# A change to a kernel

A Trainium2 kernel in raw Bass. Each change is traced through the code before it is run; then its result is given, and at the end why.

## The inputs

From the reference program:

~~~python
kernel_name = 'mk_prb_d1_jaxref_r8_c2b5ee'
~~~

The reference program's inputs, by name, type and shape:

~~~text
L0_attn_x: float32 [16, 256, 128]
L0_attn_Wq: float32 [128, 128]
L0_attn_bq: float32 [128]
L0_attn_Wk: float32 [128, 128]
L0_attn_bk: float32 [128]
L0_attn_Wv: float32 [128, 128]
L0_attn_bv: float32 [128]
L0_attn_Wq2: float32 [128, 128]
L0_attn_bq2: float32 [128]
L0_attn_Wk2: float32 [128, 128]
L0_attn_bk2: float32 [128]
L0_attn_Wv2: float32 [128, 128]
L0_attn_bv2: float32 [128]
L0_attn_Wo: float32 [128, 128]
L0_attn_bo: float32 [128]
L0_attn_gamma: float32 [128]
L0_attn_beta: float32 [128]
L0_ffn_wg: float32 [64, 128]
L0_ffn_shared_w1: float32 [768, 128]
L0_ffn_shared_w2: float32 [128, 384]
L0_ffn_expert_w1: float32 [64, 768, 128]
L0_ffn_expert_w2: float32 [64, 128, 384]
~~~

## The kernel

This version passes the check below. Parts that the changes do not touch are left out, as marked.

~~~python
import concourse.bass as bass
from concourse import mybir
from contextlib import ExitStack
def since(count):
    return max(count, 0) if isinstance(count, int) else count
def moments(eng, s, t, mean, var, step, k, eps, done):
    ALU = mybir.AluOpType
    t0, t1, t2 = t[:, 0, :], t[:, 1, :], t[:, 2, :]
    eng.tensor_tensor(t0, s[:, :, 1], s[:, :, 4], ALU.add).then_inc(step, 1)
    eng.tensor_tensor(t1, s[:, :, 1], s[:, :, 4], ALU.subtract).then_inc(step, 1)
    eng.tensor_tensor(t2, s[:, :, 2], s[:, :, 5], ALU.add).then_inc(step, 1)
    eng.wait_ge(step, k + 3)
    eng.tensor_scalar(mean, t0, 0.5, None, ALU.mult).then_inc(step, 1)
    eng.scalar_tensor_tensor(t1, t1, 0.25, t1, ALU.mult, ALU.mult).then_inc(step, 1)
    eng.wait_ge(step, k + 5)
    eng.scalar_tensor_tensor(t2, t2, 1.0 / 128, t1, ALU.mult, ALU.add).then_inc(step, 1)
    eng.wait_ge(step, k + 6)
    eng.tensor_scalar(var, t2, eps, None, ALU.add).then_inc(done, 1)
def block_kernel(nc, x, wqT, wkT, wvT, wq2, wk2, wv2, wo, bq, bk, bv, bq2, bk2, bv2, bo, gamma, beta,
                 wgT, shared_w, expert_w, ident_d, upper_d, before_d, slot_d, cols_d, block4_d, jrow_d,
                 earlier_d, head_d, out):
    fp32, fp16, bf16, i32 = mybir.dt.float32, mybir.dt.float16, mybir.dt.bfloat16, mybir.dt.int32
    ALU, ACT, AX = mybir.AluOpType, mybir.ActivationFunctionType, mybir.AxisListType
    P = 128
    B, L, D = x.shape
    T = B * L
    NT = T // P
    TB = L // P
    E = wgT.shape[1]
    M = 4
    NG = E // M
    CAP, TOPK = 160, 8
    REST = CAP - P
    FC = expert_w.shape[2] // P // 3
    ROW = D + E
    H, DH = 16, D // 16
    NGP = NG + 2
    EPS_LN, EPS_ATT, EPS_QK = 1e-5, 1e-3, 1e-6
    F32_EPS = 1.1920929e-07
    NC_X = 4
    TC = NT // NC_X
    assert NG == B and M * NT == P and P + REST == CAP
    ctx = ExitStack()
    with ctx:
        def sb(name, shape, dt=fp32):
            return ctx.enter_context(nc.sbuf_tensor(name, shape, dt))
        def sem(name):
            return ctx.enter_context(nc.semaphore(name))
        def dram(name, shape, dt=fp32):
            return nc.dram_tensor(name, shape, dt, kind="Internal").ap()
        xng = dram("xng", [T + P, ROW])
        cum_d = dram("cum_d", [E, NT, P], fp16)
        acc = dram("acc", [T + P, D])
        ident = sb("ident", [P, P])
        upper_f, upper = sb("upper_f", [P, P]), sb("upper", [P, P], bf16)
        before_f, before = sb("before_f", [P, P]), sb("before", [P, P], fp16)
        slot_f, slot = sb("slot_f", [P, CAP]), sb("slot", [P, CAP], fp16)
        cols = sb("cols", [P, 8])
        block4 = sb("block4", [P, M])
        jrow = sb("jrow", [P, M + 1])
        earlier, head = sb("earlier", [P, P]), sb("head", [P, P])
        ones, half = sb("ones", [P, P]), sb("half", [P, 8])
# ... lines 63 to 97 left out
        ohr = sb("ohr", [P, M, REST], fp16)
        thr, cnt, tok, hit = (sb(n, [P, M + 1]) for n in ("thr", "cnt", "tok", "hit"))
        le = sb("le", [P, M + 1, P], fp16)
        v_all = sb("v_all", [P, NGP, M + 1])
        idx_all = sb("idx_all", [P, NGP, M + 1], i32)
        idx_g, idx_s = sb("idx_g", [P, M + 1], i32), sb("idx_s", [P, M + 1], i32)
        gath = sb("gath", [P, M + 1, ROW])
        ew = [sb(f"ew{m}", [P, 9 * P]) for m in range(M)]
        xe = sb("xe", [P, M, CAP])
        si, ac = sb("si", [P, 2, FC, CAP]), sb("ac", [P, 2, FC, CAP])
        wr_t, wrest = sb("wr_t", [P, M]), sb("wrest", [P, 1])
        ys = sb("ys", [P, M + 2, D])
        vrep, eq, dup_t = sb("vrep", [P, P]), sb("eq", [P, P]), sb("dup_t", [P, P])
        dup, first, vr = sb("dup", [P, 1]), sb("first", [P, 1]), sb("vr", [P, 1])
        u1, eu, f = (sb(n, [P, TB, 2 * D]) for n in ("u1", "eu", "f"))
        vT = sb("vT", [P, L])
        S_s, qk = sb("S_s", [P, D]), sb("qk", [P, TB, D])
# ... lines 115 to 118 left out
        bank = [ctx.enter_context(nc.psum_tensor(f"bank{i}", [P, 512], fp32)) for i in range(8)]
# ... lines 120 to 134 left out
        gate_c, wt_c, gw_ready, wrest_c = sem("gate_c"), sem("wt_c"), sem("gw_ready"), sem("wrest_c")
        h2_ready = sem("h2_ready")
        waited, waited_sp = sem("waited"), sem("waited_sp")
        gw_out = [sem(f"gw_out{s}") for s in range(2)]
        cump_ready, cum_ready = sem("cump_ready"), sem("cum_ready")
        cum_out = [sem(f"cum_out{s}") for s in range(2)]
        cum_in, tab_zero, cntf_done = sem("cum_in"), sem("tab_zero"), sem("cntf_done")
        base_mm, base_done, jb_done = sem("base_mm"), sem("base_done"), sem("jb_done")
        oh_ready, tab_mm, tab_step, idx_ready = (sem(n) for n in ("oh_ready", "tab_mm", "tab_step", "idx_ready"))
        idxg_c, idxs_c = sem("idxg_copied"), sem("idxs_copied")
        g_in = [sem(f"gathered{m}") for m in range(M + 1)]
        w_in = [sem(f"expert_in{m}") for m in range(M)]
        s_shw = sem("shared_in")
        xeP, xe_done, wrest_done = sem("xe_psum"), sem("xe_done"), sem("wrest_done")
        h_ready, si_ready, ac_ready, y_ready, y_used = (sem(n) for n in
            ("h_ready", "silu_ready", "act_ready", "y_ready", "y_used"))
        ys_ready, s_sc = sem("ys_ready"), [sem(f"scattered{m}") for m in range(M + 1)]
        vrep_ready, vrepT_ready, eq_step, idxs_ready, sum_mm, ysum_ready = (sem(n) for n in
            ("vrep_ready", "vrepT_ready", "eq_step", "idxrest_ready", "sum_mm", "ysum_ready"))
# ... lines 154 to 167 left out
        Y, R, X, A = (bank[3], bank[4]), bank[5], bank[6], bank[7]
        UNITS = M
        NCONST, NATT_IN, NZERO = 9, 17, 7
        ORDER_G = (M, 0, 1, 2, 3)
        def hview(u, which, n):
            return bank[(2 * u + 1 - which) % 3][:, 0:FC * n].rearrange("p (c n) -> p c n", c=FC)
# ... lines 174 to 210 left out
            def store_residual(a):
                sp.wait_ge(res_step, 5 * a + 5)
                sp.sem_inc(waited_sp, 1)
                sp.dma_start(res_st[a, :, :, :], x_sb[:, bass.ds(TB * a, TB), :]).then_inc(res_out, 16)
# ... lines 215 to 228 left out
            def loads(g):
                for m in range(M):
                    sp.wait_ge(y_ready, UNITS * g + 1 + m)
                    sp.sem_inc(waited_sp, 1)
                    sp.dma_start(ew[m][:, :], expert_w[M * g + M + m, :, :]).then_inc(w_in[m], 16)
# ... lines 234 to 237 left out
        def _(pool):
# ... lines 239 to 258 left out
            def attention_rstd(a):
                pool.wait_ge(v2_ready, a + 1)
                pool.tensor_tensor(m2[:, 5, :], m2[:, 4, :], half[:, 0:TB], ALU.pow).then_inc(r2_ready, 1)
# ... lines 262 to 277 left out
                pool.wait_ge(gw_out[s], 16 * B // 2)
            pool.wait_ge(zero_out, 16 * NZERO)
            added_to = (out, acc)
            def gather(g, m):
                pool.wait_ge(idx_ready, g + 1)
                pool.wait_ge(g_in[m], 16 * g)
                pool.sem_inc(waited, 1)
                pool.tensor_copy(idx_g[:, m:m + 1], idx_all[:, g, m:m + 1]).then_inc(idxg_c, 1)
                pool.wait_ge(idxg_c, (M + 1) * g + ORDER_G.index(m) + 1)
                pool.sem_inc(waited, 1)
                pool.indirect_dma_start(out=gath[:, m, :], out_offset=None, in_=xng,
                                        in_offset=bass.IndirectOffsetOnAxis(ap=idx_g[:, m:m + 1], axis=0)
                                        ).then_inc(g_in[m], 16)
            def scatter(g, m):
                prev = {0: 4, 1: 3, 2: 0, 3: 1, 4: 2}[m]
                pool.wait_ge(s_sc[prev], 16 * (g + (1 if prev < m else 0)))
                pool.wait_ge(s_sc[m], 16 * g)
                if m < M:
                    pool.sem_inc(waited, 1)
                    pool.tensor_copy(idx_s[:, m:m + 1], idx_all[:, g, m:m + 1]).then_inc(idxs_c, 1)
                    pool.wait_ge(idxs_c, M * g + m + 1)
                    pool.wait_ge(ys_ready, (M + 1) * g + m + 1)
                    src = ys[:, m, :]
                else:
                    pool.wait_ge(idxs_ready, g + 1)
                    pool.wait_ge(ysum_ready, g + 1)
                    src = ys[:, M + 1, :]
                pool.sem_inc(waited, 1)
                pool.indirect_dma_start(out=added_to[m % 2], out_offset=bass.IndirectOffsetOnAxis(ap=idx_s[:, m:m + 1], axis=0),
                                        in_=src, in_offset=None, compute_op=ALU.add).then_inc(s_sc[m], 16)
            def group(g, last):
                if not last:
                    pool.wait_ge(wrest_done, g + 1)
                    pool.wait_ge(xeP, (M + 1) * g + 2)
                    gather(g + 1, M)
                for m in range(M):
                    scatter(g, m)
                    if not last:
                        gather(g + 1, m)
                scatter(g, M)
            for m in ORDER_G:
                gather(0, m)
            pool.wait_ge(res_out, 16 * B)
            group(0, False)
            with pool.Fori(1, NG - 1) as g:
                group(g, False)
            group(NG - 1, True)
            for m in range(M + 1):
                pool.wait_ge(s_sc[m], 16 * NG)
            pool.dma_start(out[0:T, :].rearrange("(p r) d -> p (r d)", p=P), acc[0:T, :].rearrange("(p r) d -> p (r d)", p=P),
                           max_dma_last_dim=4096, accum_op=ALU.add).then_inc(out_sem, 16)
            pool.wait_ge(out_sem, 16)
        @block.scalar
        def _(act):
# ... lines 332 to 336 left out
            act.dma_start(out[T:T + P, :], zeros[:, 0:D]).then_inc(zero_out, 16)
            act.dma_start(xng[T:T + P, :], zeros[:, 0:ROW]).then_inc(zero_out, 16)
            def shared_silu(a, k):
                act.wait_ge(sh_h2, 2 * a + k + 1)
                act.activation(si[:, k, :, 0:P], hview(k, 1, P), ACT.Silu).then_inc(sh_si, 1)
            def step(b, s, attend):
                a = None if not attend else b - 1 if b is not None else B - 1
# ... lines 344 to 362 left out
                if b is not None:
                    act.wait_ge(cump_ready, b + 1)
                    act.wait_ge(cum_out[s], 16 * ((b - s) // 2 if isinstance(b, int) else ring_i))
                    act.activation(cum[:, s, :, :], RT[0:E, 0:L].rearrange("e (j t) -> e j t", j=TB),
                                   ACT.Copy).then_inc(cum_ready, 1)
                if attend:
                    act.wait_ge(oTp_ready, a + 1)
                    act.wait_ge(z_ready, a)
                    act.activation(oT_s[:, :], A1[:, 0:L], ACT.Copy).then_inc(oT_done, 1)
            step(0, 0, False)
            step(1, 1, True)
# ... lines 374 to 377 left out
            def silu(g, u):
                act.wait_ge(h2_ready, UNITS * g + u + 1)
                act.activation(si[:, u % 2, :, :], hview(u, 1, CAP), ACT.Silu).then_inc(si_ready, 1)
            def xe_copy(g, k):
                act.wait_ge(xeP, (M + 1) * g + max(k, 1) + 1)
                if k == 0:
                    act.wait_ge(h_ready, UNITS * g)
                    act.activation(xe[:, :, P:CAP], X[:, 0:P].rearrange("p (m r) -> p m r", m=M),
                                   ACT.Copy).then_inc(xe_done, 1)
                else:
                    r = 1 if k == 1 else 0
                    act.activation(xe[:, k - 1, 0:P], X[:, r * P:(r + 1) * P], ACT.Copy).then_inc(xe_done, 1)
            def group(g):
                xe_copy(g, 0)
                xe_copy(g, 1)
                silu(g, 0)
                xe_copy(g, 2)
                silu(g, 1)
                xe_copy(g, 3)
                silu(g, 2)
                xe_copy(g, 4)
                silu(g, 3)
            group(0)
            with act.Fori(1, NG) as g:
                group(g)
        @block.vector
        def _(dve):
            dve.memset(ones[:, :], 1.0).then_inc(set_done, 1)
            dve.memset(zeros[:, :], 0.0).then_inc(zdone, 1)
            for c in range(NC_X):
# ... lines 408 to 428 left out
            def shared_act(a, k):
                dve.wait_ge(sh_si, 2 * a + k + 1)
                dve.wait_ge(sh_h, 2 * a + k + 1)
                dve.wait_ge(sh_y, 2 * a)
                dve.tensor_tensor(ac[:, k, :, 0:P], si[:, k, :, 0:P], hview(k, 0, P), ALU.mult).then_inc(sh_ac, 1)
            def finish_scale(a):
                dve.wait_ge(v2_ready, a + 1)
                for j in range(TB):
                    dve.scalar_tensor_tensor(yg[:, j, :], y[:, j, :], m2[:, 3, j:j + 1], gamma_b[:, :], ALU.subtract, ALU.mult).then_inc(res_step, 1)
            def finish_rstd(a):
                dve.wait_ge(res_step, 5 * a + 2)
                dve.wait_ge(r2_ready, a + 1)
                for j in range(TB):
                    dve.tensor_scalar(yg[:, j, :], yg[:, j, :], m2[:, 5, j:j + 1], None, ALU.mult).then_inc(res_step, 1)
            def finish_add(a):
                xg = x_sb[:, bass.ds(TB * a, TB), :]
                dve.wait_ge(res_step, 5 * a + 4)
                dve.wait_ge(y_used, a + 1)
                dve.tensor_tensor(xg, xg, yg[:, :, :], ALU.add).then_inc(res_step, 1)
# ... lines 448 to 548 left out
            dve.wait_ge(base_mm, 1)
            dve.tensor_copy(base[:, :], bank[5][:, 0:NGP]).then_inc(base_done, 1)
            dve.wait_ge(cntf_done, 1)
            dve.tensor_tensor(nxt[:, :], bank[5][:, 0:NGP], cnt_f[:, :], ALU.add).then_inc(base_done, 1)
            dve.wait_ge(base_done, 2)
            for m in range(M):
                dve.tensor_scalar(jb[:, :, m, 1], base[:, :], block4[:, m:m + 1], None, ALU.mult).then_inc(jb_done, 1)
            dve.tensor_copy(jb[:, :, M, 1], base[:, :]).then_inc(jb_done, 1)
            dve.tensor_copy(jb[:, :, :, 0], jrow[:, :].unsqueeze(1).to_broadcast([P, NGP, M + 1])).then_inc(jb_done, 1)
            def table_hot(q):
                dve.wait_ge(tab_mm, q)
                dve.tensor_scalar(ge[:, :], slot[:, :], base[:, bass.ds(q, 1)], None, ALU.is_ge).then_inc(oh_ready, 1)
                dve.wait_ge(oh_ready, 3 * q + 1)
                dve.scalar_tensor_tensor(oh[:, :], slot[:, :], nxt[:, bass.ds(q, 1)], ge[:, :], ALU.is_lt, ALU.mult).then_inc(oh_ready, 1)
                dve.wait_ge(oh_ready, 3 * q + 2)
                dve.tensor_tensor(ohr[:, :, :], oh[:, P:CAP].unsqueeze(1).to_broadcast([P, M, REST]),
                                  block4[:, :].unsqueeze(2).to_broadcast([P, M, REST]), ALU.mult).then_inc(oh_ready, 1)
            def table_tokens(q):
                N = 8
                small = X[:, P:P + 10].rearrange("p (k a) -> p k a", a=2)
                dve.wait_ge(tab_mm, q + 1)
                dve.wait_ge(idx_ready, q)
                dve.tensor_tensor(thr[:, :], cols[:, 0:M + 1], small[:, :, 1], ALU.subtract).then_inc(tab_step, 1)
                dve.wait_ge(tab_step, N * q + 1)
                dve.tensor_tensor(le[:, 0:M, :], A[:, :].rearrange("p (m t) -> p m t", m=M),
                                  thr[:, 0:M].unsqueeze(2).to_broadcast([P, M, P]), ALU.is_le).then_inc(tab_step, 1)
                dve.tensor_scalar(le[:, M, :], X[:, 0:P], thr[:, M:M + 1], None, ALU.is_le).then_inc(tab_step, 1)
                dve.tensor_scalar(hit[:, :], small[:, :, 0], 0.0, None, ALU.is_gt).then_inc(tab_step, 1)
                dve.wait_ge(tab_step, N * q + 4)
                dve.tensor_reduce(cnt[:, :], le[:, :, :], AX.X, ALU.add).then_inc(tab_step, 1)
                dve.wait_ge(tab_step, N * q + 5)
                dve.scalar_tensor_tensor(tok[:, :], small[:, :, 0], float(P), cnt[:, :], ALU.mult, ALU.add).then_inc(tab_step, 1)
                dve.wait_ge(tab_step, N * q + 6)
                dve.scalar_tensor_tensor(tok[:, :], tok[:, :], cols[:, 6:7], hit[:, :], ALU.subtract, ALU.mult).then_inc(tab_step, 1)
                dve.wait_ge(tab_step, N * q + 7)
                dve.tensor_scalar(v_all[:, q, :], tok[:, :], cols[:, 5:6], None, ALU.add).then_inc(tab_step, 1)
                dve.wait_ge(tab_step, N * q + 8)
                dve.tensor_copy(idx_all[:, q, :], v_all[:, q, :]).then_inc(idx_ready, 1)
            def act_mul(g, u):
                dve.wait_ge(si_ready, UNITS * g + u + 1)
                dve.wait_ge(h_ready, UNITS * g + u + 1)
                dve.wait_ge(y_ready, UNITS * g + max(u - 1, 0))
                dve.tensor_tensor(ac[:, u % 2, :, :], si[:, u % 2, :, :], hview(u, 0, CAP), ALU.mult).then_inc(ac_ready, 1)
            def y_copy(g, m):
                dve.wait_ge(y_ready, UNITS * g + 1 + m)
                dve.wait_ge(s_sc[m], 16 * g)
                r = m % 2
                dve.tensor_scalar(ys[:, m, :], Y[r][:, 0:P], gath[:, m, bass.ds(D + M * g + m, 1)],
                                  None, ALU.mult).then_inc(ys_ready, 1)
            def group(g):
                dve.wait_ge(idx_ready, g + 1)
                dve.tensor_scalar(vrep[:, :], ones[:, :], v_all[:, g, M:M + 1], None, ALU.mult).then_inc(vrep_ready, 1)
                dve.wait_ge(g_in[M], 16 * g + 16)
                dve.tensor_tensor(wr_t[:, :], gath[:, M, bass.ds(D + M * g, M)], block4[:, :], ALU.mult).then_inc(wrest_c, 1)
                dve.wait_ge(wrest_c, g + 1)
                dve.tensor_reduce(wrest[:, :], wr_t[:, :], AX.X, ALU.add).then_inc(wrest_done, 1)
                dve.wait_ge(vrepT_ready, g + 1)
                dve.wait_ge(sum_mm, g)
                dve.tensor_scalar(eq[:, :], R[:, 0:P], v_all[:, g, M:M + 1], None, ALU.is_equal).then_inc(eq_step, 1)
                table_hot(g + 2)
                act_mul(g, 0)
                dve.wait_ge(eq_step, 5 * g + 1)
                dve.tensor_tensor(dup_t[:, :], eq[:, :], earlier[:, :], ALU.mult).then_inc(eq_step, 1)
                dve.wait_ge(eq_step, 5 * g + 2)
                dve.tensor_reduce(dup[:, :], dup_t[:, :], AX.X, ALU.add).then_inc(eq_step, 1)
                dve.wait_ge(eq_step, 5 * g + 3)
                dve.tensor_scalar(first[:, :], dup[:, :], 0.5, None, ALU.is_lt).then_inc(eq_step, 1)
                act_mul(g, 1)
                y_copy(g, 0)
                dve.wait_ge(eq_step, 5 * g + 4)
                dve.scalar_tensor_tensor(vr[:, :], v_all[:, g, M:M + 1], cols[:, 5:6], first[:, :], ALU.subtract, ALU.mult).then_inc(eq_step, 1)
                act_mul(g, 2)
                y_copy(g, 1)
                dve.wait_ge(eq_step, 5 * g + 5)
                dve.wait_ge(s_sc[M], 16 * g)
                dve.tensor_scalar(idx_s[:, M:M + 1], vr[:, :], cols[:, 5:6], None, ALU.add).then_inc(idxs_ready, 1)
                act_mul(g, 3)
                y_copy(g, 2)
                table_tokens(g + 2)
                y_copy(g, 3)
                dve.wait_ge(wrest_done, g + 1)
                dve.tensor_scalar(ys[:, M, :], R[:, 0:P], wrest[:, 0:1], None, ALU.mult).then_inc(ys_ready, 1)
                dve.wait_ge(sum_mm, g + 1)
                dve.wait_ge(s_sc[M], 16 * g)
                dve.tensor_copy(ys[:, M + 1, :], R[:, 0:P]).then_inc(ysum_ready, 1)
            for q in range(2):
                table_hot(q)
                dve.wait_ge(jb_done, M + 2)
                table_tokens(q)
            group(0)
            with dve.Fori(1, NG) as g:
                group(g)
        @block.tensor
        def _(pe):
            pe.wait_ge(s_w, 16 * NATT_IN)
# ... lines 644 to 650 left out
            def shared_up(a, k, sa):
                for half_ in (1, 0):
                    pe.wait_ge(sh_ac, 2 * a)
                    pe.wait_ge(sh_si, 2 * a + (k if half_ == 0 else 0))
                    for c in range(FC):
                        w = shw[:, (half_ * FC + c) * P:(half_ * FC + c + 1) * P]
                        last = pe.matmul(hview(k, half_, P)[:, c, :], w, xT[:, sa, k * P:(k + 1) * P], start=True, stop=True)
                    last.then_inc(sh_h2 if half_ else sh_h, 1)
            def shared_down(a, k):
                pe.wait_ge(sh_ac, 2 * a + k + 1)
                pe.wait_ge(y_used, a)
                for c in range(FC):
                    last = pe.matmul(YS[:, k * P:(k + 1) * P], ac[:, k, c, 0:P], shw[:, (2 * FC + c) * P:(2 * FC + c + 1) * P],
                                     start=(c == 0), stop=(c == FC - 1))
                last.then_inc(sh_y, 1)
# ... lines 666 to 725 left out
            pe.wait_ge(cum_in, 16 * 2 * M)
            pe.matmul(bank[5][:, 0:NGP], before[:, :], cumL[:, :, P - 1], start=True, stop=True).then_inc(base_mm, 1)
            def table(q):
                pe.wait_ge(oh_ready, 3 * q + 3)
                pe.matmul(A[:, :], oh[:, 0:P], cumR[:, q, :, :].rearrange("p m t -> p (m t)"), start=True, stop=True)
                pe.matmul(X[:, P:P + 8], oh[:, 0:P], jb[:, q, 0:M, :].rearrange("p m a -> p (m a)"), start=True, stop=True)
                pe.matmul(X[:, 0:P], ohr[:, :, :].rearrange("p m r -> p (m r)"), cumL[:, q, :], start=True, stop=True)
                pe.matmul(X[:, P + 8:P + 10], ohr[:, :, :].rearrange("p m r -> p (m r)"), jb[:, q, M, :], start=True, stop=True).then_inc(tab_mm, 1)
            def up(g, u):
                pe.wait_ge(ac_ready, UNITS * g + max(u - 1, 0))
                pe.wait_ge(xe_done, (M + 1) * g + u + 2)
                pe.wait_ge(w_in[u], 16 * g + 16)
                for half_ in (1, 0):
                    if half_ == 0:
                        pe.wait_ge(si_ready, UNITS * g + u)
                    for c in range(FC):
                        k = half_ * FC + c
                        last = pe.matmul(hview(u, half_, CAP)[:, c, :], ew[u][:, k * P:(k + 1) * P], xe[:, u, :], start=True, stop=True)
                    last.then_inc(h2_ready if half_ else h_ready, 1)
            def down(g, m):
                r = m % 2
                pe.wait_ge(ac_ready, UNITS * g + m + 1)
                pe.wait_ge(ys_ready, (M + 1) * g + max(m - 1, 0))
                for c in range(FC):
                    pe.matmul(Y[r][:, 0:P], ac[:, r, c, 0:P], ew[m][:, (6 + c) * P:(7 + c) * P],
                              start=(c == 0), stop=(c == FC - 1))
                pe.wait_ge(eq_step, 5 * g + 1)
                for c in range(FC):
                    last = pe.matmul(R[32 * m:32 * m + 32, 0:P], ac[:, r, c, P:CAP], ew[m][:, (6 + c) * P:(7 + c) * P],
                                     start=(c == 0), stop=(c == FC - 1))
                last.then_inc(y_ready, 1)
            def rows_T(g, k):
                if k == 1:
                    pe.wait_ge(g_in[M], 16 * g + 16)
                    pe.wait_ge(g_in[0], 16 * g + 16)
                    pe.transpose(X[:, 0:P], gath[:, M, 0:D], ident[:, :])
                    pe.transpose(X[:, P:2 * P], gath[:, 0, 0:D], ident[:, :]).then_inc(xeP, 2)
                else:
                    pe.wait_ge(g_in[k - 1], 16 * g + 16)
                    pe.wait_ge(xe_done, (M + 1) * g + k)
                    pe.transpose(X[:, 0:P], gath[:, k - 1, 0:D], ident[:, :]).then_inc(xeP, 1)
            def group(g):
                pe.wait_ge(idx_ready, g + 2)
                rows_T(g, 1)
                pe.wait_ge(vrep_ready, g + 1)
                pe.wait_ge(ysum_ready, g)
                pe.transpose(R[:, 0:P], vrep[:, :], ident[:, :]).then_inc(vrepT_ready, 1)
                up(g, 0)
                rows_T(g, 2)
                up(g, 1)
                down(g, 0)
                rows_T(g, 3)
                up(g, 2)
                down(g, 1)
                rows_T(g, 4)
                up(g, 3)
                down(g, 2)
                pe.wait_ge(xe_done, (M + 1) * (g + 1))
                table(g + 2)
                down(g, 3)
                pe.wait_ge(ys_ready, (M + 1) * g + M + 1)
                pe.matmul(R[:, 0:P], eq[:, :], ys[:, M, :], start=True, stop=True).then_inc(sum_mm, 1)
            pe.wait_ge(jb_done, M + 2)
            table(0)
            pe.wait_ge(idx_ready, 1)
            table(1)
            group(0)
            with pe.Fori(1, NG) as g:
                group(g)
_VECTORS = ['bq', 'bk', 'bv', 'bq2', 'bk2', 'bv2', 'bo', 'gamma', 'beta']
def kernel(**inputs):
    import numpy as _np
    import concourse.bacc as _bacc
    from concourse import mybir as _mybir
    from concourse.bass_utils import run_bass_kernel_spmd as _run
    a = {n: _np.asarray(v) for n, v in inputs.items()}
    P, M = 128, 4
    x = a['L0_attn_x']
    B, L, D = x.shape
    NT = B * L // P
    def packed(w1, w2):
        up = _np.swapaxes(w1, -1, -2)
        down = _np.swapaxes(w2, -1, -2)
        c = down.shape[-2] // P
        down = down.reshape(down.shape[:-2] + (c, P, D))
        down = _np.swapaxes(down, -3, -2).reshape(down.shape[:-3] + (P, c * D))
        return _np.concatenate([up, down], axis=-1)
    arrays = {'x': x}
    for n in ('Wq', 'Wk', 'Wv'):
        arrays[n + 'T'] = a['L0_attn_' + n].T
    for n in ('Wq2', 'Wk2', 'Wv2', 'Wo'):
        arrays[n] = a['L0_attn_' + n]
    for n in _VECTORS:
        arrays[n] = a['L0_attn_' + n]
    arrays['wgT'] = a['L0_ffn_wg'].T
    arrays['shared_w'] = packed(a['L0_ffn_shared_w1'], a['L0_ffn_shared_w2'])
    arrays['expert_w'] = packed(a['L0_ffn_expert_w1'], a['L0_ffn_expert_w2'])
    p = _np.arange(P)
    row, col = p[:, None], p[None, :]
    rest = P + p % 32
    cols = _np.stack([p, p, p, p, rest, B * L + p, B * L + p + P, -_np.ones(P)], axis=1)
    block4 = (row // 32 == _np.arange(M)[None, :])
    jrow = _np.concatenate([block4 * (row % 32 + 1), row % 32 + 1], axis=1)
    constants = {
        'ident': row == col,
        'upper': row <= col,
        'before': (row // 32 == col // 32) & (row < col),
        'slots': _np.broadcast_to(_np.arange(160)[None, :], (P, 160)),
        'cols': cols,
        'block4': block4,
        'jrow': jrow,
        'earlier': col < row,
        'head': row // 8 == col // 8,
    }
    for n, v in constants.items():
        arrays['c_' + n] = v.astype(_np.float32)
    nc = _bacc.Bacc("TRN2", target_bir_lowering=False, num_devices=1)
    given, args = {}, []
    for n, v in arrays.items():
        v = _np.ascontiguousarray(v)
        given[f"in_{n}"] = v
        args.append(nc.dram_tensor(f"in_{n}", v.shape, _mybir.dt.from_np(v.dtype), kind="ExternalInput").ap())
    args.append(nc.dram_tensor("out_0", (B * L + P, D), _mybir.dt.float32, kind="ExternalOutput").ap())
    block_kernel(nc, *args)
    r = _run(nc, [given], core_ids=[0])
    return r.results[0]["out_0"][:B * L].reshape(B, L, D)
~~~

## The check

Each version is built for the chip and then run in the instruction-level simulator with its race detector on. The run must end, and the outputs must be finite and agree with the reference within bounds. A version can fail by a data race, a semaphore race, a deadlock, NaN or inf, wrong values, a read of memory that it has not written, or a refusal by the build. The simulator fills memory that was never written with NaN and refuses most reads of bytes that still belong to an earlier tile.

## Change 1, to the kernel above

~~~diff
--- before.py
+++ after.py
@@ -34,7 +34,7 @@
     FC = expert_w.shape[2] // P // 3
     ROW = D + E
     H, DH = 16, D // 16
-    NGP = NG + 2
+    NGP = NG + 1
     EPS_LN, EPS_ATT, EPS_QK = 1e-5, 1e-3, 1e-6
     F32_EPS = 1.1920929e-07
     NC_X = 4
@@ -98,17 +98,17 @@
         ohr = sb("ohr", [P, M, REST], fp16)
         thr, cnt, tok, hit = (sb(n, [P, M + 1]) for n in ("thr", "cnt", "tok", "hit"))
         le = sb("le", [P, M + 1, P], fp16)
+        nar = sb("nar", [P, P + 2 * (M + 1)])
         v_all = sb("v_all", [P, NGP, M + 1])
-        idx_all = sb("idx_all", [P, NGP, M + 1], i32)
-        idx_g, idx_s = sb("idx_g", [P, M + 1], i32), sb("idx_s", [P, M + 1], i32)
-        gath = sb("gath", [P, M + 1, ROW])
+        idx_g, idx_s = sb("idx_g", [P, 2, M + 1], i32), sb("idx_s", [P, 2, M + 1], i32)
+        gath = sb("gath", [P, 2, M + 1, ROW])
         ew = [sb(f"ew{m}", [P, 9 * P]) for m in range(M)]
-        xe = sb("xe", [P, M, CAP])
+        xe = sb("xe", [P, 2, M, CAP])
         si, ac = sb("si", [P, 2, FC, CAP]), sb("ac", [P, 2, FC, CAP])
-        wr_t, wrest = sb("wr_t", [P, M]), sb("wrest", [P, 1])
+        wr_t, wrest = sb("wr_t", [P, M]), sb("wrest", [P, 2])
         ys = sb("ys", [P, M + 2, D])
-        vrep, eq, dup_t = sb("vrep", [P, P]), sb("eq", [P, P]), sb("dup_t", [P, P])
-        dup, first, vr = sb("dup", [P, 1]), sb("first", [P, 1]), sb("vr", [P, 1])
+        vrep, eq, dup_t = sb("vrep", [P, P]), sb("eq", [P, 2, P]), sb("dup_t", [P, P])
+        dup, first_, vr = sb("dup", [P, 1]), sb("first", [P, 1]), sb("vr", [P, 1])
         u1, eu, f = (sb(n, [P, TB, 2 * D]) for n in ("u1", "eu", "f"))
         vT = sb("vT", [P, L])
         S_s, qk = sb("S_s", [P, D]), sb("qk", [P, TB, D])
@@ -141,7 +141,7 @@
         cum_in, tab_zero, cntf_done = sem("cum_in"), sem("tab_zero"), sem("cntf_done")
         base_mm, base_done, jb_done = sem("base_mm"), sem("base_done"), sem("jb_done")
         oh_ready, tab_mm, tab_step, idx_ready = (sem(n) for n in ("oh_ready", "tab_mm", "tab_step", "idx_ready"))
-        idxg_c, idxs_c = sem("idxg_copied"), sem("idxs_copied")
+        idxs_c, nar_done, rest_done = sem("idxs_copied"), sem("narrow_copied"), sem("rest_scaled")
         g_in = [sem(f"gathered{m}") for m in range(M + 1)]
         w_in = [sem(f"expert_in{m}") for m in range(M)]
         s_shw = sem("shared_in")
@@ -278,50 +278,59 @@
                 pool.wait_ge(gw_out[s], 16 * B // 2)
             pool.wait_ge(zero_out, 16 * NZERO)
             added_to = (out, acc)
-            def gather(g, m):
-                pool.wait_ge(idx_ready, g + 1)
-                pool.wait_ge(g_in[m], 16 * g)
-                pool.sem_inc(waited, 1)
-                pool.tensor_copy(idx_g[:, m:m + 1], idx_all[:, g, m:m + 1]).then_inc(idxg_c, 1)
-                pool.wait_ge(idxg_c, (M + 1) * g + ORDER_G.index(m) + 1)
-                pool.sem_inc(waited, 1)
-                pool.indirect_dma_start(out=gath[:, m, :], out_offset=None, in_=xng,
-                                        in_offset=bass.IndirectOffsetOnAxis(ap=idx_g[:, m:m + 1], axis=0)
+            def gather(g, p, m):
+                pool.indirect_dma_start(out=gath[:, p, m, :], out_offset=None, in_=xng,
+                                        in_offset=bass.IndirectOffsetOnAxis(ap=idx_g[:, p, m:m + 1], axis=0)
                                         ).then_inc(g_in[m], 16)
-            def scatter(g, m):
-                prev = {0: 4, 1: 3, 2: 0, 3: 1, 4: 2}[m]
-                pool.wait_ge(s_sc[prev], 16 * (g + (1 if prev < m else 0)))
-                pool.wait_ge(s_sc[m], 16 * g)
+            def scatter(g, p, m):
+                prev = {0: 3, 1: M, 2: 0, 3: 1, M: 2}[m]
+                pool.wait_ge(s_sc[prev], 16 * (g + (1 if m >= 2 else 0)))
                 if m < M:
-                    pool.sem_inc(waited, 1)
-                    pool.tensor_copy(idx_s[:, m:m + 1], idx_all[:, g, m:m + 1]).then_inc(idxs_c, 1)
-                    pool.wait_ge(idxs_c, M * g + m + 1)
-                    pool.wait_ge(ys_ready, (M + 1) * g + m + 1)
+                    pool.wait_ge(idxs_c, g + 1)
+                    pool.wait_ge(ys_ready, M * g + m + 1)
                     src = ys[:, m, :]
                 else:
                     pool.wait_ge(idxs_ready, g + 1)
                     pool.wait_ge(ysum_ready, g + 1)
                     src = ys[:, M + 1, :]
                 pool.sem_inc(waited, 1)
-                pool.indirect_dma_start(out=added_to[m % 2], out_offset=bass.IndirectOffsetOnAxis(ap=idx_s[:, m:m + 1], axis=0),
+                pool.indirect_dma_start(out=added_to[(p + m) % 2],
+                                        out_offset=bass.IndirectOffsetOnAxis(ap=idx_s[:, p, m:m + 1], axis=0),
                                         in_=src, in_offset=None, compute_op=ALU.add).then_inc(s_sc[m], 16)
-            def group(g, last):
-                if not last:
-                    pool.wait_ge(wrest_done, g + 1)
-                    pool.wait_ge(xeP, (M + 1) * g + 2)
-                    gather(g + 1, M)
-                for m in range(M):
-                    scatter(g, m)
-                    if not last:
-                        gather(g + 1, m)
-                scatter(g, M)
+            def group(g, p, first, last):
+                if not first:
+                    scatter(g - 1, 1 - p, 2)
+                if not last:
+                    pool.wait_ge(idx_ready, g + 2)
+                    if not first:
+                        pool.wait_ge(wrest_done, g)
+                        pool.wait_ge(xeP, (M + 1) * g)
+                    pool.sem_inc(waited, 1)
+                    gather(g + 1, 1 - p, M)
+                    gather(g + 1, 1 - p, 0)
+                if not first:
+                    scatter(g - 1, 1 - p, 3)
+                if not last:
+                    gather(g + 1, 1 - p, 1)
+                if not first:
+                    scatter(g - 1, 1 - p, M)
+                if not last:
+                    gather(g + 1, 1 - p, 2)
+                scatter(g, p, 0)
+                if not last:
+                    gather(g + 1, 1 - p, 3)
+                scatter(g, p, 1)
+            pool.wait_ge(idx_ready, 1)
             for m in ORDER_G:
-                gather(0, m)
+                gather(0, 0, m)
             pool.wait_ge(res_out, 16 * B)
-            group(0, False)
-            with pool.Fori(1, NG - 1) as g:
-                group(g, False)
-            group(NG - 1, True)
+            group(0, 0, True, False)
+            with pool.Fori(0, NG // 2 - 1) as i:
+                group(2 * i + 1, 1, False, False)
+                group(2 * i + 2, 0, False, False)
+            group(NG - 1, 1, False, True)
+            for m in (2, 3, M):
+                scatter(NG - 1, 1, m)
             for m in range(M + 1):
                 pool.wait_ge(s_sc[m], 16 * NG)
             pool.dma_start(out[0:T, :].rearrange("(p r) d -> p (r d)", p=P), acc[0:T, :].rearrange("(p r) d -> p (r d)", p=P),
@@ -378,28 +387,67 @@
             def silu(g, u):
                 act.wait_ge(h2_ready, UNITS * g + u + 1)
                 act.activation(si[:, u % 2, :, :], hview(u, 1, CAP), ACT.Silu).then_inc(si_ready, 1)
-            def xe_copy(g, k):
-                act.wait_ge(xeP, (M + 1) * g + max(k, 1) + 1)
+            def xe_copy(g, p, k):
                 if k == 0:
-                    act.wait_ge(h_ready, UNITS * g)
-                    act.activation(xe[:, :, P:CAP], X[:, 0:P].rearrange("p (m r) -> p m r", m=M),
+                    act.wait_ge(xeP, (M + 1) * g + 2)
+                    act.activation(xe[:, p, :, P:CAP], X[:, 0:P].rearrange("p (m r) -> p m r", m=M),
                                    ACT.Copy).then_inc(xe_done, 1)
                 else:
+                    act.wait_ge(xeP, (M + 1) * g + k + 1)
                     r = 1 if k == 1 else 0
-                    act.activation(xe[:, k - 1, 0:P], X[:, r * P:(r + 1) * P], ACT.Copy).then_inc(xe_done, 1)
-            def group(g):
-                xe_copy(g, 0)
-                xe_copy(g, 1)
+                    act.activation(xe[:, p, k - 1, 0:P], X[:, r * P:(r + 1) * P], ACT.Copy).then_inc(xe_done, 1)
+            def y_copy(g, p, m):
+                act.wait_ge(y_ready, UNITS * g + 1 + m)
+                act.wait_ge(s_sc[m], 16 * g)
+                act.activation(ys[:, m, :], Y[m % 2][:, 0:P], ACT.Copy,
+                               scale=gath[:, p, m, bass.ds(D + M * g + m, 1)]).then_inc(ys_ready, 1)
+            def narrow_copy(q):
+                act.wait_ge(tab_mm, q + 1)
+                act.wait_ge(idx_ready, q)
+                act.activation(nar[:, :], X[:, 0:P + 2 * (M + 1)], ACT.Copy).then_inc(nar_done, 1)
+            def rest_copy(g, p):
+                act.wait_ge(wrest_done, g + 1)
+                act.wait_ge(y_ready, UNITS * (g + 1))
+                act.activation(ys[:, M, :], R[:, 0:P], ACT.Copy, scale=wrest[:, p:p + 1]).then_inc(rest_done, 1)
+            def sum_copy(g):
+                act.wait_ge(sum_mm, g + 1)
+                act.wait_ge(s_sc[M], 16 * g)
+                act.activation(ys[:, M + 1, :], A[:, 0:P], ACT.Copy).then_inc(ysum_ready, 1)
+            def group(g, p, first, last):
+                if not first:
+                    y_copy(g - 1, 1 - p, 2)
                 silu(g, 0)
-                xe_copy(g, 2)
+                xe_copy(g, p, 2)
+                if not first:
+                    y_copy(g - 1, 1 - p, 3)
+                    rest_copy(g - 1, 1 - p)
                 silu(g, 1)
-                xe_copy(g, 3)
+                xe_copy(g, p, 3)
+                if not first:
+                    sum_copy(g - 1)
+                y_copy(g, p, 0)
                 silu(g, 2)
-                xe_copy(g, 4)
+                xe_copy(g, p, 4)
+                y_copy(g, p, 1)
+                if not last:
+                    narrow_copy(g + 2)
                 silu(g, 3)
-            group(0)
-            with act.Fori(1, NG) as g:
-                group(g)
+                if not last:
+                    xe_copy(g + 1, 1 - p, 0)
+                    xe_copy(g + 1, 1 - p, 1)
+            narrow_copy(0)
+            narrow_copy(1)
+            xe_copy(0, 0, 0)
+            xe_copy(0, 0, 1)
+            group(0, 0, True, False)
+            with act.Fori(0, NG // 2 - 1) as i:
+                group(2 * i + 1, 1, False, False)
+                group(2 * i + 2, 0, False, False)
+            group(NG - 1, 1, False, True)
+            y_copy(NG - 1, 1, 2)
+            y_copy(NG - 1, 1, 3)
+            rest_copy(NG - 1, 1)
+            sum_copy(NG - 1)
         @block.vector
         def _(dve):
             dve.memset(ones[:, :], 1.0).then_inc(set_done, 1)
@@ -563,17 +611,17 @@
                 dve.wait_ge(oh_ready, 3 * q + 2)
                 dve.tensor_tensor(ohr[:, :, :], oh[:, P:CAP].unsqueeze(1).to_broadcast([P, M, REST]),
                                   block4[:, :].unsqueeze(2).to_broadcast([P, M, REST]), ALU.mult).then_inc(oh_ready, 1)
-            def table_tokens(q):
-                N = 8
-                small = X[:, P:P + 10].rearrange("p (k a) -> p k a", a=2)
-                dve.wait_ge(tab_mm, q + 1)
-                dve.wait_ge(idx_ready, q)
+            small = nar[:, P:P + 2 * (M + 1)].rearrange("p (k a) -> p k a", a=2)
+            N = 8
+            def table_compare(q):
+                dve.wait_ge(nar_done, q + 1)
                 dve.tensor_tensor(thr[:, :], cols[:, 0:M + 1], small[:, :, 1], ALU.subtract).then_inc(tab_step, 1)
                 dve.wait_ge(tab_step, N * q + 1)
                 dve.tensor_tensor(le[:, 0:M, :], A[:, :].rearrange("p (m t) -> p m t", m=M),
                                   thr[:, 0:M].unsqueeze(2).to_broadcast([P, M, P]), ALU.is_le).then_inc(tab_step, 1)
-                dve.tensor_scalar(le[:, M, :], X[:, 0:P], thr[:, M:M + 1], None, ALU.is_le).then_inc(tab_step, 1)
+                dve.tensor_scalar(le[:, M, :], nar[:, 0:P], thr[:, M:M + 1], None, ALU.is_le).then_inc(tab_step, 1)
                 dve.tensor_scalar(hit[:, :], small[:, :, 0], 0.0, None, ALU.is_gt).then_inc(tab_step, 1)
+            def table_tokens(q, p):
                 dve.wait_ge(tab_step, N * q + 4)
                 dve.tensor_reduce(cnt[:, :], le[:, :, :], AX.X, ALU.add).then_inc(tab_step, 1)
                 dve.wait_ge(tab_step, N * q + 5)
@@ -583,61 +631,61 @@
                 dve.wait_ge(tab_step, N * q + 7)
                 dve.tensor_scalar(v_all[:, q, :], tok[:, :], cols[:, 5:6], None, ALU.add).then_inc(tab_step, 1)
                 dve.wait_ge(tab_step, N * q + 8)
-                dve.tensor_copy(idx_all[:, q, :], v_all[:, q, :]).then_inc(idx_ready, 1)
+                dve.tensor_copy(idx_g[:, p, :], v_all[:, q, :]).then_inc(idx_ready, 1)
             def act_mul(g, u):
                 dve.wait_ge(si_ready, UNITS * g + u + 1)
                 dve.wait_ge(h_ready, UNITS * g + u + 1)
-                dve.wait_ge(y_ready, UNITS * g + max(u - 1, 0))
+                dve.wait_ge(y_ready, since(UNITS * g + u - 1))
                 dve.tensor_tensor(ac[:, u % 2, :, :], si[:, u % 2, :, :], hview(u, 0, CAP), ALU.mult).then_inc(ac_ready, 1)
-            def y_copy(g, m):
-                dve.wait_ge(y_ready, UNITS * g + 1 + m)
-                dve.wait_ge(s_sc[m], 16 * g)
-                r = m % 2
-                dve.tensor_scalar(ys[:, m, :], Y[r][:, 0:P], gath[:, m, bass.ds(D + M * g + m, 1)],
-                                  None, ALU.mult).then_inc(ys_ready, 1)
-            def group(g):
+            def group(g, p, first, last):
+                vM = v_all[:, g, M:M + 1]
                 dve.wait_ge(idx_ready, g + 1)
-                dve.tensor_scalar(vrep[:, :], ones[:, :], v_all[:, g, M:M + 1], None, ALU.mult).then_inc(vrep_ready, 1)
-                dve.wait_ge(g_in[M], 16 * g + 16)
-                dve.tensor_tensor(wr_t[:, :], gath[:, M, bass.ds(D + M * g, M)], block4[:, :], ALU.mult).then_inc(wrest_c, 1)
+                if not first:
+                    act_mul(g - 1, 3)
+                if not last:
+                    table_tokens(g + 1, 1 - p)
+                dve.wait_ge(vrepT_ready, g)
+                dve.tensor_scalar(vrep[:, :], ones[:, :], vM, None, ALU.mult).then_inc(vrep_ready, 1)
+                dve.wait_ge(vrepT_ready, g + 1)
+                dve.wait_ge(sum_mm, since(g - 1))
+                dve.tensor_scalar(eq[:, p, :], A[:, 0:P], vM, None, ALU.is_equal).then_inc(eq_step, 1)
+                act_mul(g, 0)
+                if not first:
+                    dve.wait_ge(s_sc[3], 16 * (g - 1))
+                    dve.wait_ge(s_sc[M], 16 * (g - 1))
+                dve.tensor_copy(idx_s[:, p, 0:M], idx_g[:, p, 0:M]).then_inc(idxs_c, 1)
+                dve.tensor_tensor(wr_t[:, :], gath[:, p, M, bass.ds(D + M * g, M)], block4[:, :], ALU.mult).then_inc(wrest_c, 1)
                 dve.wait_ge(wrest_c, g + 1)
-                dve.tensor_reduce(wrest[:, :], wr_t[:, :], AX.X, ALU.add).then_inc(wrest_done, 1)
-                dve.wait_ge(vrepT_ready, g + 1)
-                dve.wait_ge(sum_mm, g)
-                dve.tensor_scalar(eq[:, :], R[:, 0:P], v_all[:, g, M:M + 1], None, ALU.is_equal).then_inc(eq_step, 1)
-                table_hot(g + 2)
-                act_mul(g, 0)
+                dve.wait_ge(rest_done, since(g - 1))
+                dve.tensor_reduce(wrest[:, p:p + 1], wr_t[:, :], AX.X, ALU.add).then_inc(wrest_done, 1)
+                if not last:
+                    table_hot(g + 2)
+                act_mul(g, 1)
                 dve.wait_ge(eq_step, 5 * g + 1)
-                dve.tensor_tensor(dup_t[:, :], eq[:, :], earlier[:, :], ALU.mult).then_inc(eq_step, 1)
+                dve.tensor_tensor(dup_t[:, :], eq[:, p, :], earlier[:, :], ALU.mult).then_inc(eq_step, 1)
                 dve.wait_ge(eq_step, 5 * g + 2)
                 dve.tensor_reduce(dup[:, :], dup_t[:, :], AX.X, ALU.add).then_inc(eq_step, 1)
                 dve.wait_ge(eq_step, 5 * g + 3)
-                dve.tensor_scalar(first[:, :], dup[:, :], 0.5, None, ALU.is_lt).then_inc(eq_step, 1)
-                act_mul(g, 1)
-                y_copy(g, 0)
+                dve.tensor_scalar(first_[:, :], dup[:, :], 0.5, None, ALU.is_lt).then_inc(eq_step, 1)
                 dve.wait_ge(eq_step, 5 * g + 4)
-                dve.scalar_tensor_tensor(vr[:, :], v_all[:, g, M:M + 1], cols[:, 5:6], first[:, :], ALU.subtract, ALU.mult).then_inc(eq_step, 1)
+                dve.scalar_tensor_tensor(vr[:, :], vM, cols[:, 5:6], first_[:, :], ALU.subtract, ALU.mult).then_inc(eq_step, 1)
+                dve.wait_ge(eq_step, 5 * g + 5)
+                dve.tensor_scalar(idx_s[:, p, M:M + 1], vr[:, :], cols[:, 5:6], None, ALU.add).then_inc(idxs_ready, 1)
                 act_mul(g, 2)
-                y_copy(g, 1)
-                dve.wait_ge(eq_step, 5 * g + 5)
-                dve.wait_ge(s_sc[M], 16 * g)
-                dve.tensor_scalar(idx_s[:, M:M + 1], vr[:, :], cols[:, 5:6], None, ALU.add).then_inc(idxs_ready, 1)
-                act_mul(g, 3)
-                y_copy(g, 2)
-                table_tokens(g + 2)
-                y_copy(g, 3)
-                dve.wait_ge(wrest_done, g + 1)
-                dve.tensor_scalar(ys[:, M, :], R[:, 0:P], wrest[:, 0:1], None, ALU.mult).then_inc(ys_ready, 1)
-                dve.wait_ge(sum_mm, g + 1)
-                dve.wait_ge(s_sc[M], 16 * g)
-                dve.tensor_copy(ys[:, M + 1, :], R[:, 0:P]).then_inc(ysum_ready, 1)
-            for q in range(2):
-                table_hot(q)
-                dve.wait_ge(jb_done, M + 2)
-                table_tokens(q)
-            group(0)
-            with dve.Fori(1, NG) as g:
-                group(g)
+                if not last:
+                    table_compare(g + 2)
+            table_hot(0)
+            dve.wait_ge(jb_done, M + 2)
+            table_compare(0)
+            table_tokens(0, 0)
+            table_hot(1)
+            table_compare(1)
+            group(0, 0, True, False)
+            with dve.Fori(0, NG // 2 - 1) as i:
+                group(2 * i + 1, 1, False, False)
+                group(2 * i + 2, 0, False, False)
+            group(NG - 1, 1, False, True)
+            act_mul(NG - 1, 3)
         @block.tensor
         def _(pe):
             pe.wait_ge(s_w, 16 * NATT_IN)
@@ -731,67 +779,84 @@
                 pe.matmul(X[:, P:P + 8], oh[:, 0:P], jb[:, q, 0:M, :].rearrange("p m a -> p (m a)"), start=True, stop=True)
                 pe.matmul(X[:, 0:P], ohr[:, :, :].rearrange("p m r -> p (m r)"), cumL[:, q, :], start=True, stop=True)
                 pe.matmul(X[:, P + 8:P + 10], ohr[:, :, :].rearrange("p m r -> p (m r)"), jb[:, q, M, :], start=True, stop=True).then_inc(tab_mm, 1)
-            def up(g, u):
-                pe.wait_ge(ac_ready, UNITS * g + max(u - 1, 0))
+            def up(g, p, u):
                 pe.wait_ge(xe_done, (M + 1) * g + u + 2)
                 pe.wait_ge(w_in[u], 16 * g + 16)
                 for half_ in (1, 0):
-                    if half_ == 0:
+                    if u > 0 and half_ == 1:
+                        pe.wait_ge(ac_ready, since(UNITS * g + u - 1))
+                    else:
                         pe.wait_ge(si_ready, UNITS * g + u)
+                        if u == 0 and half_ == 0:
+                            pe.wait_ge(ac_ready, UNITS * g)
                     for c in range(FC):
                         k = half_ * FC + c
-                        last = pe.matmul(hview(u, half_, CAP)[:, c, :], ew[u][:, k * P:(k + 1) * P], xe[:, u, :], start=True, stop=True)
+                        last = pe.matmul(hview(u, half_, CAP)[:, c, :], ew[u][:, k * P:(k + 1) * P], xe[:, p, u, :], start=True, stop=True)
                     last.then_inc(h2_ready if half_ else h_ready, 1)
             def down(g, m):
                 r = m % 2
                 pe.wait_ge(ac_ready, UNITS * g + m + 1)
-                pe.wait_ge(ys_ready, (M + 1) * g + max(m - 1, 0))
+                pe.wait_ge(ys_ready, since(M * g + m - 1))
                 for c in range(FC):
                     pe.matmul(Y[r][:, 0:P], ac[:, r, c, 0:P], ew[m][:, (6 + c) * P:(7 + c) * P],
                               start=(c == 0), stop=(c == FC - 1))
-                pe.wait_ge(eq_step, 5 * g + 1)
+                if m == 0:
+                    pe.wait_ge(rest_done, g)
                 for c in range(FC):
                     last = pe.matmul(R[32 * m:32 * m + 32, 0:P], ac[:, r, c, P:CAP], ew[m][:, (6 + c) * P:(7 + c) * P],
                                      start=(c == 0), stop=(c == FC - 1))
                 last.then_inc(y_ready, 1)
-            def rows_T(g, k):
+            def rows_T(g, p, k):
                 if k == 1:
+                    pe.wait_ge(nar_done, g + 2)
                     pe.wait_ge(g_in[M], 16 * g + 16)
+                    pe.transpose(X[:, 0:P], gath[:, p, M, 0:D], ident[:, :])
                     pe.wait_ge(g_in[0], 16 * g + 16)
-                    pe.transpose(X[:, 0:P], gath[:, M, 0:D], ident[:, :])
-                    pe.transpose(X[:, P:2 * P], gath[:, 0, 0:D], ident[:, :]).then_inc(xeP, 2)
+                    pe.transpose(X[:, P:2 * P], gath[:, p, 0, 0:D], ident[:, :]).then_inc(xeP, 2)
                 else:
                     pe.wait_ge(g_in[k - 1], 16 * g + 16)
                     pe.wait_ge(xe_done, (M + 1) * g + k)
-                    pe.transpose(X[:, 0:P], gath[:, k - 1, 0:D], ident[:, :]).then_inc(xeP, 1)
-            def group(g):
-                pe.wait_ge(idx_ready, g + 2)
-                rows_T(g, 1)
+                    pe.transpose(X[:, 0:P], gath[:, p, k - 1, 0:D], ident[:, :]).then_inc(xeP, 1)
+            def rest_sum(g, p):
+                pe.wait_ge(rest_done, g + 1)
+                pe.matmul(A[:, 0:P], eq[:, p, :], ys[:, M, :], start=True, stop=True).then_inc(sum_mm, 1)
+            def group(g, p, first, last):
+                up(g, p, 0)
+                rows_T(g, p, 2)
+                if not first:
+                    down(g - 1, 3)
                 pe.wait_ge(vrep_ready, g + 1)
-                pe.wait_ge(ysum_ready, g)
-                pe.transpose(R[:, 0:P], vrep[:, :], ident[:, :]).then_inc(vrepT_ready, 1)
-                up(g, 0)
-                rows_T(g, 2)
-                up(g, 1)
+                pe.wait_ge(tab_step, 8 * (g + 1) + 2)
+                pe.transpose(A[:, 0:P], vrep[:, :], ident[:, :]).then_inc(vrepT_ready, 1)
+                up(g, p, 1)
+                rows_T(g, p, 3)
+                pe.wait_ge(eq_step, 5 * g + 1)
+                if not first:
+                    rest_sum(g - 1, 1 - p)
                 down(g, 0)
-                rows_T(g, 3)
-                up(g, 2)
+                up(g, p, 2)
+                rows_T(g, p, 4)
                 down(g, 1)
-                rows_T(g, 4)
-                up(g, 3)
+                if not last:
+                    pe.wait_ge(ysum_ready, g)
+                    pe.wait_ge(xe_done, (M + 1) * (g + 1))
+                    table(g + 2)
+                up(g, p, 3)
+                if not last:
+                    rows_T(g + 1, 1 - p, 1)
                 down(g, 2)
-                pe.wait_ge(xe_done, (M + 1) * (g + 1))
-                table(g + 2)
-                down(g, 3)
-                pe.wait_ge(ys_ready, (M + 1) * g + M + 1)
-                pe.matmul(R[:, 0:P], eq[:, :], ys[:, M, :], start=True, stop=True).then_inc(sum_mm, 1)
             pe.wait_ge(jb_done, M + 2)
             table(0)
             pe.wait_ge(idx_ready, 1)
             table(1)
-            group(0)
-            with pe.Fori(1, NG) as g:
-                group(g)
+            rows_T(0, 0, 1)
+            group(0, 0, True, False)
+            with pe.Fori(0, NG // 2 - 1) as i:
+                group(2 * i + 1, 1, False, False)
+                group(2 * i + 2, 0, False, False)
+            group(NG - 1, 1, False, True)
+            down(NG - 1, 3)
+            rest_sum(NG - 1, 1)
 _VECTORS = ['bq', 'bk', 'bv', 'bq2', 'bk2', 'bv2', 'bo', 'gamma', 'beta']
 def kernel(**inputs):
     import numpy as _np
~~~

### Trace

1. The hunks in order.
 - `NGP = NG + 1`: table count.
 - `nar` is added, `idx_all` goes, and `idx_g`, `idx_s`, `gath`, `xe`, `eq`, `wrest` gain two slots.
 - `idxg_c` goes; `nar_done`, `rest_done` come.
 - Pool: `gather` loses its waits and copy; `scatter` has a new chain; groups run in pairs.
 - ACT: `xe_copy` is slotted; it gains `y_copy`, `narrow_copy`, `rest_copy`, `sum_copy`.
 - DVE: table work is split into compare and tokens; the group is reordered.
 - PE: new waits in `up` and `down`; the vrep transpose and rest sum move from R to A; tails are added after the last group.

2. Table bounds. `group(NG-2)` calls `table(NG)`, the last one, so index NG fits NGP = NG+1. The lines filling `cumL` and `cumR` are left out. Prologue: `table_hot(0)` gives oh_ready 3, `table(0)` tab_mm 1, `narrow_copy(0)` nar_done 1, compare and tokens tab_step 8 and idx_ready 1. Then table 1 gives nar_done 2 and tab_step 12. Nothing waits backward here.

3. Banks of `hview`. u=0 uses h2 bank 0, h bank 1; u=1 uses 2,0; u=2 uses 1,2; u=3 uses 0,1. Is bank 0 free at `up(g,0)`? `pe.wait_ge(si_ready, UNITS * g + u)` covers silu(g-1,3), and `ac_ready >= 4g` covers bank 1. For u=1, ac_ready 4g covers bank 2 and si_ready 4g+1 bank 0. u=2 and u=3 fit likewise. `si` slot 0 at silu(g,0) needs act_mul(g-1,2). PE's `down(g-1,2)` waited ac_ready 4g-1 before that up, so it closes.

4. `ac` and Y. act_mul(g,u) waits y_ready 4g+u-1, the down that last read its slot. down(g,m) waits ys_ready 4g+m-1, the copy two units back. At g=0 `since` yields zero for the first unit, where the count would be -1. `ys_ready` now grows by 4 per group, and the scatter's `M * g + m + 1` agrees.

5. Bank X. `rows_T(g+1,1)` waits nar_done g+3, so the table's X data has been copied. `table(g+2)` waits xe_done 5(g+1), so all five copies are made. xeP grows 2+1+1+1 = 5. `nar` is rewritten only after idx_ready g+2, hence after table_tokens(g+1) has read it. This closes.

6. Bank A. The transpose in group g waits tab_step 8(g+1)+2, the large compare of table g+1. `eq_step >= 5g+1` then precedes rest_sum(g-1), whose reader sum_copy is covered by `ysum_ready >= g` before table(g+2). In the last group tab_step reaches 8NG+4 against 8NG+2 asked. The final rest_sum waits rest_done NG, issued on ACT after sum_copy(NG-2). No two engines share A unordered.

7. R, rest and eq. down(g,0) waits rest_done g, so R has been read. `wrest[p]` is rewritten after rest_done g-1. `eq[p]` is rewritten after sum_mm g-1. rest_copy(g) needs y_ready 4g+4, beyond rest_sum(g-1) on PE.

8. Could the engines lock? For g=1: ACT y_copy(0,2) needs down(0,2), which follows rows_T(1,1), which needs gathers(1) M and 0 from Pool group 0. Those need only idx_ready 2, from table_tokens(1) at the start of DVE group 0. Pool scatter(0,2) in group 1 follows y_copy(0,2). scatter(0,3) needs y_copy(0,3), which follows xe_copy(1,2), supplied by gather(1,1), already issued in group 0. In a middle trip gather(g+1,1) sits behind scatter(g-1,3), which needs only group g's earlier transposes. No cycle appears.

9. Scatter order. Targets alternate: group p=0 gives 0,1,0,1,0 and p=1 gives 1,0,1,0,1. The map `{0: 3, 1: M, 2: 0, 3: 1, M: 2}` names the preceding scatter into the same tensor. Each `s_sc` is waited in full before its next use: s_sc[0] by m=2, s_sc[1] by 3, s_sc[2] by M, s_sc[3] by the next 0, s_sc[M] by the next 1.

10. Buffer reuse in `gath`. gather(g+1) overwrites group g-1's slot. The M slot waits wrest_done g and xeP 5g; slots 0 to 3 are behind the scatter waits on ys_ready. `idx_g` is rewritten by table_tokens(g+1) after act_mul(g-1,3), which lies past rows_T(g-1,4), so gathers(g-1) are complete. The new DVE read of gath M is reached through h_ready 4g+1, after PE's g_in wait. The data slots close, if g_in is trustworthy.

11. Is `g_in[m]` trustworthy? The removed line is `pool.wait_ge(g_in[m], 16 * g)`. Trip 0: Pool waits idx_ready 1 and issues gathers(0) for M,0,1,2,3, each adding 16. It then waits res_out and, in group 0, `pool.wait_ge(idx_ready, g + 2)`, i.e. 2. With `first` true, no wrest_done, xeP or scatter wait applies. It issues gather(1,1,M), also adding 16 to g_in[M]. idx_ready 2 comes from table_tokens(1), depending on tab_step, nar_done and tab_mm, never on gather(0). gather(0,M) may thus be in flight beside gather(1,M).

12. PE's first wait is `pe.wait_ge(g_in[M], 16 * g + 16)`, i.e. 16. Increments of either gather can meet it. The Trainium skill ("DMA: Bandwidth & Descriptors") says the 16 engines finish independently, that two DMAs in flight on one semaphore can fill a wait early, and that one queue does not order their completion. The same holds for g_in[0], [1] and [2] in group 0.

13. Do later trips close it? Before gather(g+1,M), scatter(g-1,2) needs ys_ready 4g-1, hence down(g-1,2), after rows_T(g,1): M and 0 close. For m=1, y_copy(g-1,3) follows xe_copy(g,2); for m=2, sum_copy(g-1) follows xe_copy(g,3). For m=3, scatter(g,0) needs y_copy(g,0), after down(g,0). `rows_T(g, p, 4)`, the only wait for g_in[3] at 16g+16, stands after down(g,0) on PE, and xe_copy(g,4) after y_copy(g,0) on ACT. So g_in[3] stays open in group 0.

14. Operands. ACT reads PSUM and SBUF with fp32 output, and scale is a [P,1] column, all legal. `nar` is P+10 wide, matching X's used columns. The total SBUF size cannot be formed from printed lines; growth is several KiB.

15. Weighing. Banks, slots, chains and counts hold. One fault is left: `g_in` increments of successive groups are unordered, structurally so in group 0, m=3 included. Whether a run shows stale rows depends on timing, but a race detector on semaphores should meet gather(1,M) against PE's wait for 16 first. The forecast is a semaphore race, with doubt about whether the detector takes one Pool queue as ordered.

Verdict before the run: it fails with a semaphore race (chance of passing: 39 in 100).

### Result

The version failed with a semaphore race.

~~~text
SemaphoreRace: Pool (I-440) increments semaphore 165:gathered4 from 16 to 32 and is not ordered after PE (I-2428)'s wait for it >= 16, which can be met by Pool (I-422) (incremented it to 16) and also by this update: on hardware the wait may pass after either.
~~~

## Trying a fix

Steps 11 to 13 found it. Semaphore 165 is `g_in[M]`: I-422 is likely `gather(0, 0, M)`, I-440 `gather(1, 1, M)`, and I-2428 the wait for 16 in `rows_T(0, 0, 1)`. One wait inside `gather` orders all five semaphores, `g_in[3]` included.

~~~diff
--- before.py
+++ after.py
@@ -280,4 +280,6 @@
             added_to = (out, acc)
             def gather(g, p, m):
+                pool.wait_ge(g_in[m], 16 * g)
+                pool.sem_inc(waited, 1)
                 pool.indirect_dma_start(out=gath[:, p, m, :], out_offset=None, in_=xng,
                                         in_offset=bass.IndirectOffsetOnAxis(ap=idx_g[:, p, m:m + 1], axis=0)
~~~

Each gather now starts after every earlier increment of its own semaphore, which are the ones that PE's waits counted, for all m and in every trip. The new wait needs only DMAs already issued, so it adds no cycle. The slots stay doubled. `waited` rises once more per gather, still less often than in the original. The remaining doubt is a second race or a table bound in left-out lines; the recounted chains of `s_sc`, `idx_s`, A and X close. Chance of passing: 84 in 100.

The patched version passed the check.

The pass confirms that the wait for 16g inside `gather` orders the increments; the patched version was not run on a chip. It cures the fault for all five semaphores, g_in[3] included, and leaves the doubled slots alone. It gives up the overlap of two successive gathers of one index, and Pool work queued behind the wait is held too. The added `sem_inc` was not tested alone.

## Why change 1 failed

The rule is in the Trainium skill's page "DMA: Bandwidth & Descriptors": the 16 engines finish independently, so two DMAs in flight on one semaphore can fill a wait early. An increment is safe when it is ordered after the wait, or after the increments that the wait counted.

Before the change, `pool.wait_ge(g_in[m], 16 * g)` gave the second order for every index, and the unconditional wait on xeP gave the first for M and 0. On a chip PE could transpose rows that have not landed (not run).

The trace in hindsight. The forecast of a semaphore race was right. Steps 11 and 12 decided it. Step 13's further opening also stands in the code in group 0: gather(1, 3) follows only `scatter(0, 0, 0)`, which needs ys_ready 1, while `rows_T(0, 0, 4)` follows `down(0, 0)`. The message does not name it, and the patched version closes it with the same wait. Step 15's doubt whether the detector takes one Pool queue as ordered is settled: it does not order the completions of these DMAs. Step 2 left the filling of `cumL` and `cumR` open and step 14 the space total; the patched version leaves both as they were and passed.

To carry over. When double buffering removes a wait before a DMA that reuses a completion semaphore, check for the first trip and for each buffer index that the next increment is ordered after the consumer's wait on the previous one, or after the increments which that wait counted; a free data slot does not show this.
